# A change to a kernel

A Trainium2 kernel in Tile for eight cores. Each change is traced through the code before it is run; then its result is given, and at the end why.

## The inputs

From the reference program:

~~~python
kernel_name = 'mk_perceiver_d1_seqx_r2_6412f3'
~~~

The reference program's inputs, by name, type and shape, before any split over the cores:

~~~text
x: bfloat16 [1, 512, 1024]
ctx_512: bfloat16 [1, 8192, 256]
L0_xattn_Wq: bfloat16 [1024, 1024]
L0_xattn_Wkv_expand: bfloat16 [2048, 256]
L0_xattn_Wout: bfloat16 [1024, 1024]
L0_attn_w_gate: bfloat16 [5632, 1024]
L0_attn_norm_gate: bfloat16 [1024]
L0_attn_w_down: bfloat16 [1024, 2816]
L0_attn_norm_down: bfloat16 [2816]
L0_ffn_rms_weight: bfloat16 [1024]
L0_ffn_router_w: bfloat16 [1024, 8]
L0_ffn_w_gate: bfloat16 [8, 1024, 512]
L0_ffn_w_up: bfloat16 [8, 1024, 512]
L0_ffn_w_down: bfloat16 [8, 512, 1024]
L0_ffn_sw_gate: bfloat16 [1024, 512]
L0_ffn_sw_up: bfloat16 [1024, 512]
L0_ffn_sw_down: bfloat16 [512, 1024]
~~~

## The kernel

This version passes the check below.

~~~python
from concourse import mybir
import concourse.bass as bass
from concourse.masks import make_identity
BF = mybir.dt.bfloat16
F32 = mybir.dt.float32
I32 = mybir.dt.int32
ALU = mybir.AluOpType
ACT = mybir.ActivationFunctionType
AX = mybir.AxisListType
G = [list(range(8))]
MAGIC = 12582912.0
ALL = ("core_a", "core_b", "hbm")
CAP = 32
MAN = {mybir.EngineType.PE, mybir.EngineType.DVE, mybir.EngineType.Activation, mybir.EngineType.SP}
def input_shard_spec():
    return {
        "L0_xattn_Wq": (ALL, None),
        "L0_xattn_Wout": (ALL, None),
        "L0_attn_w_down": (None, ALL),
        "L0_attn_norm_down": (ALL,),
    }
def bcast(ap, p):
    return bass.AP(ap.tensor, ap.offset, [[0, p]] + [list(d) for d in ap.ap])
def kernel(tc, ins, outs):
    nc = tc.nc
    pid = nc.sync.partition_id()
    pid_a = nc.scalar.partition_id()
    V, A, T, PL = nc.vector, nc.scalar, nc.tensor, nc.gpsimd
    share = {
        "gn": ("gn", 1), "yb": ("gn", 1),
        "probs": ("R", 1), "yr": ("R", 1),
        "woT": ("W", 1), "xa": ("W", 1),
        "pT": ("J", 1),
        "xT": ("A", 1), "qnT": ("A", 1), "wab": ("WAB", 1), "wdab": ("WAB", 1), "swg": ("WAB", 1),
        "xt": ("xt", 1), "swd": ("xt", 1), "wqc": ("wqc", 1), "z2": ("wqc", 1), "wq": ("wq", 1), "zr": ("wq", 1), "junk": ("junk", 1), "x3": ("junk", 1), "er": ("A", 1), "sd": ("J", 1), "eb": ("gn", 1),
        "fe_g": ("eg", 1), "eg": ("eg", 1), "fe_u": ("eu", 1), "eu": ("eu", 1), "fe_d": ("ed", 1), "ed": ("ed", 1),
    }
    with tc.sbuf_pool(name="sb", bufs=1) as sb, tc.psum_pool(name="ps", bufs=1) as ps:
        def S(name, shape, dt=BF):
            tag, bufs = share.get(name, (name, 1))
            return sb.tile(shape, dt, name=name, tag=tag, bufs=bufs)
        def SB(name, shape, dt, tag, bufs=2):
            return sb.tile(shape, dt, name=name, tag=tag, bufs=bufs)
        def P(name, shape=None, dt=F32, tag="mm", bufs=5):
            return ps.tile(shape or [128, 512], dt, name=name, tag=tag, bufs=bufs)
        def PT(name, shape):
            return ps.tile(shape, BF, name=name, tag="tp", bufs=2)
        def exch(dst, src, pat, kind, stream=None):
            with tc.collective(replica_groups=G, shared_outs=[dst], sems=1, stream=stream) as cc:
                (r,) = cc.sems
                inc = cc.remote_dma_broadcast_einops(dst, src, remote_sem=r, **{kind: pat})
                cc.wait_inc(r, inc, acquire=[dst])
        def after(inst, dep):
            tc.add_manual_dep(
                inst.ins, dep.ins.name,
                mybir.DependencyInfo(mybir.DependencyClass.Sync, mybir.DependencyReason.DATA),
                reason="hold the load",
            )
        def load(out, in_, dep=None, eng=None):
            i = (eng or nc.sync).dma_start(out=out, in_=in_)
            if dep is not None:
                after(i, dep)
            return i
        lo, hi = slice(0, 64), slice(64, 128)
        halves = (lo, hi)
        region = tc.manual_schedule(engines=MAN)
        region.__enter__()
        zb = S("zb", [128, 512])
        V.memset(zb[:], 0.0)
        def warm(n):
            p = P("warm")
            for _ in range(n):
                T.matmul(p[:], lhsT=zb[:, :128], rhs=zb[:], start=True, stop=True)
        wq = S("wq", [128, 1024])
        load(wq[:], ins["L0_xattn_Wq"][:, :])
        xs = S("xs", [128, 512])
        for h in range(2):
            load(xs[halves[h], :], ins["x"][0][bass.ds(pid_a * 64, 64), 512 * h : 512 * h + 512], eng=nc.scalar)
        dum = S("dum", [1, 1], F32)
        A.activation(dum[:], zb[:1, :1], ACT.Exp)
        ctx = S("ctx", [128, 4, 256])
        load(ctx[:], ins["ctx_512"][0, 0:512, :].rearrange("(a p) f -> p a f", p=128))
        xt = S("xt", [128, 4, 1024])
        load(xt[:, 3, :], ins["x"][0][384:512, :])
        wkv = S("wkv", [128, 2, 256])
        load(wkv[:], ins["L0_xattn_Wkv_expand"].rearrange("(j r) f -> r j f", j=2)[bass.ds(pid * 128, 128), :, :])
        for i in (2, 1, 0):
            load(xt[:, i, :], ins["x"][0][128 * i : 128 * i + 128, :])
        wo = S("wo", [128, 1024])
        load(wo[:], ins["L0_xattn_Wout"][:, :])
        gn = S("gn", [128, 6, 1024])
        wg_in = ins["L0_attn_w_gate"]
        def load_gn(h, part, dep=None):
            r0 = pid * 352 + 2816 * h
            if part == 0:
                load(gn[:, 3 * h : 3 * h + 2, :], wg_in[bass.ds(r0, 256), :].rearrange("(a p) f -> p a f", p=128), dep)
            else:
                load(gn[:96, 3 * h + 2, :], wg_in[bass.ds(r0 + 256, 96), :], dep)
        identf = S("identf", [128, 128], F32)
        make_identity(nc, identf[:])
        ident = S("ident", [128, 128])
        V.tensor_copy(ident[:], identf[:])
        magic = S("magic", [128, 1], F32)
        PL.memset(magic[:], MAGIC)
        mhalf = S("mhalf", [128, 4], F32)
        PL.memset(mhalf[:], -0.5)
        phalf = S("phalf", [128, 4], F32)
        PL.memset(phalf[:], 0.5)
        def power(name, in_ap, n, e):
            o = S(name, [128, n], F32)
            PL.tensor_tensor(out=o[:], in0=in_ap, in1=e[:, :n], op=ALU.pow)
            return o
        def lnstats(name, src):
            st = S(name + "_st", [128, 12], F32)
            V.bn_stats(st[:, 0:6], src)
            V.tensor_copy(st[lo, 6:12], st[hi, 0:6])
            V.tensor_copy(st[hi, 6:12], st[lo, 0:6])
            mv = S(name + "_mv", [128, 2], F32)
            V.bn_aggr(mv[:], st[:])
            return mv
        def transpose_halves(name, src):
            pt = PT(name + "_p", [128, 4, 2, 64])
            for kk in range(4):
                T.transpose(pt[:, kk].rearrange("p h i -> p (h i)"), src[:, 128 * kk : 128 * kk + 128], ident[:])
            o = S(name, [128, 8, 64])
            V.tensor_copy(o[:].rearrange("p (h kk) i -> p kk h i", h=2), pt[:])
            return o
        zf = S("zf", [128, 128], F32)
        PL.memset(zf[:], 0.0)
        maskf = S("maskf", [128, 128], F32)
        PL.affine_select(out=maskf[:], in_=zf[:], pattern=[[-1, 128]], compare_op=ALU.is_ge, fill=-1e30, base=0, channel_multiplier=1)
        mask = S("mask", [128, 128])
        PL.tensor_copy(mask[:], maskf[:])
        onesf = S("onesf", [128, 128], F32)
        PL.memset(onesf[:], 1.0)
        ones = S("ones", [128, 128])
        PL.memset(ones[:], 1.0)
        trif = S("trif", [64, 64], F32)
        PL.affine_select(out=trif[:], in_=onesf[:64, :64], pattern=[[1, 64]], compare_op=ALU.is_gt, fill=0.0, base=0, channel_multiplier=-1)
        tri = S("tri", [64, 64])
        PL.tensor_copy(tri[:], trif[:])
        iota = S("iota", [128, CAP], F32)
        PL.iota(iota[:], pattern=[[1, CAP]], base=0, channel_multiplier=0, allow_small_or_imprecise_dtypes=True)
        mod16 = S("mod16", [128, 16], F32)
        V.tensor_reduce(out=mod16[:], in_=identf[:].rearrange("q (r p) -> q p r", p=16), axis=AX.X, op=ALU.add)
        sel = S("sel", [128, 4, 64])
        PL.memset(sel[:], 0.0)
        for t in range(4):
            PL.tensor_copy(sel[:, t, t::4], mod16[:])
        rsx = S("rsx", [64, 8, 1], F32)
        rsq = S("rsq", [128, 4, 1], F32)
        ln1_st = S("ln1_st", [128, 12], F32)
        mv1 = S("mv1", [128, 2], F32)
        v1 = S("v1", [128, 1], F32)
        warm(7)
        junk = S("junk", [128, 512])
        wqm = S("wqm", [128, 1], F32)
        V.tensor_reduce(out=wqm[:], in_=wq[:], axis=AX.X, op=ALU.add)
        wqc = S("wqc", [128, 1024])
        got_q = V.tensor_scalar(wqc[:], wq[:], 1024.0, wqm[:], op0=ALU.mult, op1=ALU.subtract)
        def evac2(dst, pt, n):
            i = V.tensor_copy(dst[:, : n // 2], pt[:, : n // 2])
            A.copy(dst[:, n // 2 :], pt[:, n // 2 :])
            return i
        U16 = mybir.dt.uint16
        ctxT = S("ctxT", [128, 2, 512])
        wqT = S("wqT", [128, 8, 128])
        wkvT = S("wkvT", [128, 2, 2, 128])
        xT = S("xT", [128, 4, 8, 128])
        qT = S("qT", [128, 512])
        kT = S("kT", [128, 512])
        vv = S("vv", [128, 4, 128])
        probs = S("probs", [128, 2, 4, 512])
        nmx = S("nmx", [128, 8], F32)
        nmb = S("nmb", [128, 8], F32)
        ssum = S("ssum", [128, 8], F32)
        rsum = S("rsum", [128, 8], F32)
        dia = S("dia", [128, 8, 128])
        pT = S("pT", [128, 2, 4, 512])
        wab = S("wab", [128, 6, 1024])
        po = P("po", tag="acc", bufs=1)
        pabs = P("pabs")
        st = {}
        def tr_ctx():
            pt = PT("ctxT_p", [128, 2, 512])
            for k in range(2):
                for a in range(4):
                    T.transpose(pt[:, k, 128 * a : 128 * a + 128], ctx[:, a, 128 * k : 128 * k + 128], ident[:])
            evac2(ctxT, pt, 2)
        marks = []
        def tr_rows(name, dst, src, full=False):
            pt = PT(name, [128, 8, 128])
            for k in range(8):
                T.transpose(pt[:, k, :], src[:, 128 * k : 128 * k + 128], ident[:])
            if full:
                V.tensor_copy(dst, pt[:])
            else:
                marks.append(evac2(dst, pt, 8))
        def tr_wkv():
            pt = PT("wkvT_p", [128, 2, 2, 128])
            for k in range(2):
                for j in range(2):
                    T.transpose(pt[:, k, j, :], wkv[:, j, 128 * k : 128 * k + 128], ident[:])
            V.tensor_copy(wkvT[:], pt[:])
        def tr_x(i):
            tr_rows(f"xT_p{i}", xT[:, i], xt[:, i, :], full=(i <= 1))
        def q_pe(i):
            st["q", i] = P(f"pq{i}", [128, 128])
            for k in range(8):
                T.matmul(st["q", i][:], lhsT=wqT[:, k, :], rhs=xT[:, i, k, :], start=(k == 0), stop=(k == 7))
        def q_ev(i):
            pq = st["q", i]
            V.tensor_copy(qT[:, 128 * i : 128 * i + 128], pq[:])
        def s_pe(i):
            n = 128 * (i + 1)
            for h in range(2):
                hp = halves[h]
                if i > 0:
                    st["bank", h] = P(f"s{h}{i}")
                p_s = st["bank", h] if i > 0 else st["bank", h][:, 256:384]
                T.matmul(p_s[:, :n], lhsT=qT[hp, 128 * i : n], rhs=kT[hp, 0:n], start=True, stop=False)
                T.matmul(p_s[:, n - 128 : n], lhsT=ident[:], rhs=mask[:], start=False, stop=True)
                st["s", i, h] = p_s
        def mx(i):
            n = 128 * (i + 1)
            for h in range(2):
                c = 2 * i + h
                V.tensor_reduce(out=nmx[:, c : c + 1], in_=st["s", i, h][:, :n], axis=AX.X, op=ALU.max, negate=True)
            if i == 3:
                V.tensor_copy(rsq[lo], rsx[:, 0::2])
                V.tensor_copy(rsq[hi], rsx[:, 1::2])
            V.tensor_scalar_mul(nmb[:, 2 * i : 2 * i + 2], nmx[:, 2 * i : 2 * i + 2], rsq[:, i, :])
        def ex(i):
            n = 128 * (i + 1)
            for h in range(2):
                c = 2 * i + h
                A.activation(probs[:, h, i, :n], st["s", i, h][:, :n], ACT.Exp, bias=nmb[:, c : c + 1], scale=rsq[:, i, :], accum_out=ssum[:, c : c + 1])
        def rc(i):
            V.reciprocal(rsum[:, 2 * i : 2 * i + 2], ssum[:, 2 * i : 2 * i + 2])
            for h in range(2):
                c = 2 * i + h
                V.tensor_scalar(dia[:, c, :], ident[:], rsum[:, c : c + 1], None, op0=ALU.mult)
        def tp_pe(i):
            for h in range(2):
                c = 2 * i + h
                if h == 0 or i > 1:
                    bank = P(f"pt{h}{i}")
                p_t = bank if i > 1 else bank[:, 256 * h : 256 * h + 256]
                for j in range(i + 1):
                    T.matmul(p_t[:, 128 * j : 128 * j + 128], lhsT=probs[:, h, i, 128 * j : 128 * j + 128], rhs=dia[:, c, :], start=True, stop=True)
                st["t", i, h] = p_t
        def ev_p(i):
            n = 128 * (i + 1)
            if i > 0:
                A.copy(pT[:, 0, i, :n], st["t", i, 0][:, :n])
            else:
                V.tensor_copy(pT[:, 0, i, :n], st["t", i, 0][:, :n])
            A.copy(pT[:, 1, i, :n], st["t", i, 1][:, :n])
        def p_v(i):
            for j in range(i + 1):
                for h in range(2):
                    T.matmul(po[halves[h], 128 * i : 128 * i + 128], lhsT=vv[:, j, 64 * h : 64 * h + 64], rhs=pT[:, h, i, 128 * j : 128 * j + 128], start=(j == 0), stop=(j == i))
        def abs_and(i):
            p = 96 if i % 3 == 2 else 128
            V.tensor_scalar(wab[:p, i, :].bitcast(U16), gn[:p, i, :].bitcast(U16), 0x7FFF, None, op0=ALU.bitwise_and)
        def abs_pe(i):
            p = 96 if i % 3 == 2 else 128
            for c in range(2):
                T.matmul(pabs[:], lhsT=ones[:p, :], rhs=wab[:p, i, 512 * c : 512 * c + 512], start=(i == 0 and c == 0), stop=(i == 5 and c == 1))
        tr_ctx()
        V.bn_stats(ln1_st[:, 0:6], xs[:])
        tr_rows("wqT_p", wqT, wqc)
        V.tensor_copy(ln1_st[lo, 6:12], ln1_st[hi, 0:6])
        V.tensor_copy(ln1_st[hi, 6:12], ln1_st[lo, 0:6])
        tr_x(3)
        V.bn_aggr(mv1[:], ln1_st[:])
        V.tensor_scalar(v1[:], mv1[:, 1:2], 1e-5, 64.0 * 2.0**20, op0=ALU.add, op1=ALU.mult)
        rs1 = power("rs1", v1[:], 1, mhalf)
        exch(rsx[:], rs1[:64], "R p f -> S p R f", "repeat")
        tr_wkv()
        for h in range(2):
            for part in range(2):
                if h + part == 0:
                    load_gn(h, part, marks[1])
        q_pe(3)
        q_ev(3)
        pk = P("pk")
        for k in range(2):
            T.matmul(pk[:], lhsT=wkvT[:, k, 0, :], rhs=ctxT[:, k, :], start=(k == 0), stop=(k == 1))
        A.copy(kT[:], pk[:])
        tr_x(2)
        for h in range(2):
            for part in range(2):
                if h + part > 0:
                    load_gn(h, part, marks[2])
        s_pe(3)
        mx(3)
        for j in (2, 5):
            PL.memset(gn[96:128, j, :], 0.0)
        woT_l = S("woT_l", [128, 8, 128])
        pt = PT("woT_p", [128, 8, 128])
        for k in range(8):
            T.transpose(pt[:, k, :], wo[:, 128 * k : 128 * k + 128], ident[:])
        A.copy(woT_l[:], pt[:])
        woT = S("woT", [128, 8, 8, 128])
        exch(woT[:], woT_l[:], "R p k o -> S p R k o", "repeat")
        ex(3)
        q_pe(2)
        q_ev(2)
        tr_x(1)
        s_pe(2)
        mx(2)
        pv = P("pv", [128, 4, 128])
        for a in range(4):
            for k in range(2):
                T.matmul(pv[:, a, :], lhsT=ctxT[:, k, 128 * a : 128 * a + 128], rhs=wkvT[:, k, 1, :], start=(k == 0), stop=(k == 1))
        A.copy(vv[:], pv[:])
        ex(2)
        q_pe(1)
        q_ev(1)
        rc(3)
        tr_x(0)
        s_pe(1)
        mx(1)
        tp_pe(3)
        q_pe(0)
        q_ev(0)
        warm(2)
        ev_p(3)
        ex(1)
        rc(2)
        s_pe(0)
        mx(0)
        ex(0)
        tp_pe(2)
        warm(1)
        abs_and(0)
        ev_p(2)
        abs_and(1)
        rc(1)
        p_v(3)
        abs_pe(0)
        tp_pe(1)
        abs_and(2)
        ev_p(1)
        abs_pe(1)
        rc(0)
        p_v(2)
        tp_pe(0)
        ev_p(0)
        abs_and(3)
        abs_pe(2)
        p_v(1)
        p_v(0)
        at = S("at", [128, 8, 64])
        V.tensor_copy(at[:], po[:].rearrange("p (s t) -> p s t", s=8))
        aT = S("aT", [128, 8, 64])
        exch(aT[:], at[:], "R p S t -> S p R t", "rearrange")
        for i in (4, 5):
            abs_and(i)
        for i in range(3, 6):
            abs_pe(i)
        wst = S("wst", [128, 1], F32)
        A.activation(junk[:, :512], pabs[:], ACT.Copy, accum_out=wst[:])
        wsta = S("wsta", [128, 8], F32)
        exch(wsta[:], wst[:], "R p f -> S p (R f)", "repeat")
        A.activation(dum[:], zb[:1, :1], ACT.Silu)
        def wmean(name, allsum, n):
            s = S(name + "_s", [128, 1], F32)
            V.tensor_reduce(out=s[:], in_=allsum[:], axis=AX.X, op=ALU.add)
            m = S(name + "_m", [128, 3], F32)
            V.tensor_scalar(m[:, 0:1], s[:], 1.0 / n, 1e-5, op0=ALU.mult, op1=ALU.max)
            V.reciprocal(m[:, 1:2], m[:, 0:1])
            V.tensor_scalar_mul(m[:, 2:3], m[:, 0:1], -1.0)
            return m
        def tern_clip(w, m):
            return V.tensor_scalar(w, w, m[:, 2:3], m[:, 0:1], op0=ALU.max, op1=ALU.min)
        def tern_round(w, m):
            V.tensor_scalar(w, w, m[:, 1:2], 192.0, op0=ALU.mult, op1=ALU.add)
        wmg = wmean("wmg", wsta, 5632 * 1024)
        gnA, gnB = gn[:, :, 0:512], gn[:, :, 512:1024]
        region.__exit__(None, None, None)
        region = tc.manual_schedule(engines=MAN | {mybir.EngineType.Pool})
        region.__enter__()
        x2 = S("x2", [128, 512], F32)
        py = P("py", tag="acc", bufs=1)
        for k in range(8):
            for h in range(2):
                got_at = T.matmul(py[halves[h], :], lhsT=aT[:, k, :], rhs=woT[:, 4 * h : 4 * h + 4, k, :], start=(k == 0), stop=(k == 7))
        V.tensor_add(x2[:], py[:], xs[:])
        ngb = S("ngb", [128, 512])
        for h in range(2):
            load(ngb[halves[h], :], bcast(ins["L0_attn_norm_gate"][512 * h : 512 * h + 512], 64), got_q)
        wdn = S("wdn", [128, 8, 352])
        wdab = S("wdab", [128, 8, 352])
        load(wdn[:], ins["L0_attn_w_down"].rearrange("(a p) f -> p a f", p=128), got_at)
        ndb = S("ndb", [128, 352])
        load(ndb[:], bcast(ins["L0_attn_norm_down"][:], 128), got_at)
        rwb = S("rwb", [128, 512])
        for h in range(2):
            load(rwb[halves[h], :], bcast(ins["L0_ffn_rms_weight"][512 * h : 512 * h + 512], 64), got_at)
        rtw = S("rtw", [128, 8, 8])
        load(rtw[:], ins["L0_ffn_router_w"].rearrange("(a p) e -> p a e", p=128), got_at)
        eg = S("eg", [128, 8, 512])
        load(eg[:], ins["L0_ffn_w_gate"][bass.ds(pid, 1)].rearrange("o (a p) f -> p (o a) f", p=128), got_at)
        mv2 = lnstats("ln2", x2[:])
        v2 = S("v2", [128, 1], F32)
        PL.tensor_scalar(v2[:], mv2[:, 1:2], 1.0 + 1e-8, 1e-13, op0=ALU.mult, op1=ALU.add)
        sq2 = power("sq2", v2[:], 1, phalf)
        fl2 = S("fl2", [128, 1], F32)
        PL.tensor_scalar(fl2[:], sq2[:], 1e-5, 0.0, op0=ALU.mult, op1=ALU.add)
        c2 = power("c2", v2[:], 1, mhalf)
        z2 = S("z2", [128, 512], F32)
        V.scalar_tensor_tensor(out=z2[:], in0=x2[:], scalar=mv2[:, 0:1], in1=ngb[:], op0=ALU.subtract, op1=ALU.mult)
        am2 = S("am2", [128, 2], F32)
        V.tensor_reduce(out=am2[:, 0:1], in_=z2[:], axis=AX.X, op=ALU.max, apply_absolute_value=True)
        V.tensor_copy(am2[lo, 1:2], am2[hi, 0:1])
        V.tensor_copy(am2[hi, 1:2], am2[lo, 0:1])
        am2m = S("am2m", [128, 1], F32)
        V.tensor_max(am2m[:], am2[:, 0:1], am2[:, 1:2])
        a2 = S("a2", [128, 1], F32)
        V.tensor_scalar(a2[:], am2m[:], fl2[:], 1.0 / 127.0, op0=ALU.max, op1=ALU.mult)
        sc2 = S("sc2", [128, 1], F32)
        V.reciprocal(sc2[:], a2[:])
        zr = S("zr", [128, 512], F32)
        V.tensor_scalar(zr[:], z2[:], sc2[:], MAGIC, op0=ALU.mult, op1=ALU.add)
        qn = S("qn", [128, 512])
        V.tensor_scalar_sub(qn[:], zr[:], MAGIC)
        qnT_l = transpose_halves("qnT_l", qn)
        qnT = S("qnT", [128, 8, 8, 64])
        exch(qnT[:], qnT_l[:], "R p k t -> S p k R t", "repeat")
        wsd = S("wsd", [128, 1], F32)
        A.activation(wdab[:], wdn[:], ACT.Abs, accum_out=wsd[:])
        warm(5)
        dq1 = S("dq1", [64, 1], F32)
        V.tensor_mul(dq1[:], a2[:64], c2[:64])
        tern_clip(gnA, wmg)
        pwd = P("pwd", [128, 1])
        T.matmul(pwd[:], lhsT=onesf[:], rhs=wsd[:], start=True, stop=True)
        wsd2 = S("wsd2", [128, 1], F32)
        A.copy(wsd2[:], pwd[:])
        wsda = S("wsda", [128, 8], F32)
        exch(wsda[:], wsd2[:], "R p f -> S p (R f)", "repeat")
        pdq = P("pdq", [16, 4])
        for t in range(4):
            T.matmul(pdq[:, t : t + 1], lhsT=identf[:64, t:64:4], rhs=dq1[:], start=True, stop=True)
        tern_round(gnA, wmg)
        dq16 = S("dq16", [16, 4], F32)
        V.tensor_copy(dq16[:], pdq[:])
        dqx = S("dqx", [128, 4], F32)
        exch(dqx[:], dq16[:], "R p t -> S (R p) t", "repeat")
        got_b = tern_clip(gnB, wmg)
        tern_round(gnB, wmg)
        gT = S("gT", [128, 8, 2, 352])
        def gate_T(k):
            pt = PT(f"gT_p{k}", [128, 2, 352])
            for h in range(2):
                for j in range(3):
                    n = 128 if j < 2 else 96
                    T.transpose(pt[:, h, 128 * j : 128 * j + n], gn[:n, 3 * h + j, 128 * k : 128 * k + 128], ident[:n, :n])
            if k in (5, 7):
                V.tensor_scalar_add(gT[:, k, :, :], pt[:], -192.0)
            else:
                A.activation(gT[:, k, :, :], pt[:], ACT.Copy, bias=-192.0)
        for k in range(8):
            gate_T(k)
        wmd = wmean("wmd", wsda, 2816 * 1024)
        tern_clip(wdn[:], wmd)
        tern_round(wdn[:], wmd)
        dqa = S("dqa", [128, 4], F32)
        hw = S("hw", [128, 4, 352], F32)
        fst = S("fst", [128, 4, 2], F32)
        fsa = S("fsa", [128, 4, 8, 2], F32)
        s3 = S("s3", [128, 4], F32)
        dq3 = S("dq3", [128, 4], F32)
        hqT = S("hqT", [128, 4, 3, 128])
        hq = S("hq", [128, 4, 352])
        yb = S("yb", [128, 4, 1024])
        yr = S("yr", [128, 4, 1024])
        marks.clear()
        dT = S("dT", [128, 3, 1024])
        def down_T(j):
            n = 128 if j < 2 else 96
            pt = PT(f"dT_p{j}", [128, 1024])
            for a in range(8):
                T.transpose(pt[:n, 128 * a : 128 * a + 128], wdn[:, a, 128 * j : 128 * j + n], ident[:])
            if j == 1:
                V.tensor_scalar_add(dT[:n, j, :], pt[:n, :], -192.0)
            else:
                A.activation(dT[:n, j, :], pt[:n, :], ACT.Copy, bias=-192.0)
        def ffn1(t):
            pg = P(f"pg{t}", [128, 352])
            pu = P(f"pu{t}", [128, 352])
            for k in range(8):
                l = qnT[:, k, :, :].rearrange("p r t -> p (r t)")[:, t::4]
                mm = T.matmul(pg[:], lhsT=l, rhs=gT[:, k, 0, :], start=(k == 0), stop=(k == 7))
                if k == 0:
                    marks.append(mm)
                T.matmul(pu[:], lhsT=l, rhs=gT[:, k, 1, :], start=(k == 0), stop=(k == 7))
            return pg, pu
        def post1(t, pg, pu):
            sg = SB(f"sg{t}", [128, 352], F32, "sg")
            A.activation(sg[:], pg[:], ACT.Silu, scale=dqa[:, t : t + 1])
            hh = SB(f"hh{t}", [128, 352], F32, "hh")
            V.scalar_tensor_tensor(out=hh[:], in0=pu[:], scalar=dqa[:, t : t + 1], in1=sg[:], op0=ALU.mult, op1=ALU.mult)
            jk = SB(f"jk{t}", [128, 352], BF, "jk")
            A.activation(jk[:], hh[:], ACT.Square, accum_out=fst[:, t, 0:1])
            V.tensor_mul(hw[:, t, :], hh[:], ndb[:])
            V.tensor_reduce(out=fst[:, t, 1:2], in_=hw[:, t, :], axis=AX.X, op=ALU.max, apply_absolute_value=True)
        def send_stats(t0, t1):
            exch(fsa[:, t0:t1], fst[:, t0:t1], "R p t f -> S p t R f", "repeat")
        def stats_a(t0, t1):
            n = t1 - t0
            ssq = S(f"ssq{t0}", [128, n], F32)
            V.tensor_reduce(out=ssq[:], in_=fsa[:, t0:t1, :, 0], axis=AX.X, op=ALU.add)
            v3 = S(f"v3{t0}", [128, n], F32)
            V.tensor_scalar(v3[:], ssq[:], 1.0 / 2816, 1e-8, op0=ALU.mult, op1=ALU.add)
            st["r3", t0] = power(f"r3{t0}", v3[:], n, mhalf)
            st["v3", t0] = v3
            amx = S(f"amx{t0}", [128, n], F32)
            V.tensor_reduce(out=amx[:], in_=fsa[:, t0:t1, :, 1], axis=AX.X, op=ALU.max)
            st["amx", t0] = amx
        def stats_b(t0, t1):
            n = t1 - t0
            v3, r3, amx = st["v3", t0], st["r3", t0], st["amx", t0]
            sq3 = S(f"sq3{t0}", [128, n], F32)
            V.scalar_tensor_tensor(out=sq3[:], in0=v3[:], scalar=1e-5 / 127.0, in1=r3[:], op0=ALU.mult, op1=ALU.mult)
            a3 = S(f"a3{t0}", [128, n], F32)
            V.scalar_tensor_tensor(out=a3[:], in0=amx[:], scalar=1.0 / 127.0, in1=sq3[:], op0=ALU.mult, op1=ALU.max)
            V.reciprocal(s3[:, t0:t1], a3[:])
            V.scalar_tensor_tensor(out=dq3[:, t0:t1], in0=a3[:], scalar=wmd[:, 0:1], in1=r3[:], op0=ALU.mult, op1=ALU.mult)
        def quant(t, on_act):
            hr = SB(f"hr{t}", [128, 352], F32, "hr")
            if on_act:
                A.activation(hr[:], hw[:, t, :], ACT.Identity, scale=s3[:, t : t + 1], bias=magic[:])
            else:
                V.tensor_scalar(hr[:], hw[:, t, :], s3[:, t : t + 1], MAGIC, op0=ALU.mult, op1=ALU.add)
            return V.tensor_scalar_sub(hq[:, t, :], hr[:], MAGIC)
        def tr_h(t):
            pt = PT(f"hq_p{t}", [128, 3, 128])
            for j in range(3):
                n = 128 if j < 2 else 96
                T.transpose(pt[:n, j, :], hq[:, t, 128 * j : 128 * j + n], ident[:])
            st["h", t] = pt
        def ev_h(t):
            pt = st["h", t]
            A.copy(hqT[:, t, 0:2, :], pt[:, 0:2, :])
            V.tensor_copy(hqT[:96, t, 2, :], pt[:96, 2, :])
        def ffn2(t):
            for hf in range(2):
                pd = P(f"pd{t}{hf}")
                for j in range(3):
                    n = 128 if j < 2 else 96
                    T.matmul(pd[:], lhsT=hqT[:n, t, j, :], rhs=dT[:n, j, 512 * hf : 512 * hf + 512], start=(j == 0), stop=(j == 2))
                o = yb[:, t, 512 * hf : 512 * hf + 512]
                if hf == 0:
                    A.mul(o, pd[:], dq3[:, t : t + 1])
                else:
                    V.tensor_scalar_mul(o, pd[:], dq3[:, t : t + 1])
        def send_y(t0, t1):
            exch(yr[:, t0:t1], yb[:, t0:t1], "R (S p) t f -> S (R p) t f", "rearrange")
        p0 = ffn1(0)
        V.tensor_scalar_mul(dqa[:], dqx[:], wmg[:, 0:1])
        post1(0, *p0)
        for j in range(3):
            down_T(j)
        p1 = ffn1(1)
        post1(1, *p1)
        send_stats(0, 2)
        p2 = ffn1(2)
        post1(2, *p2)
        stats_a(0, 2)
        send_stats(2, 3)
        p3 = ffn1(3)
        warm(6)
        stats_b(0, 2)
        post1(3, *p3)
        send_stats(3, 4)
        quant(0, True)
        quant(1, True)
        tr_h(0)
        tr_h(1)
        stats_a(2, 3)
        ev_h(0)
        ev_h(1)
        stats_b(2, 3)
        got_q2 = quant(2, False)
        ffn2(0)
        tr_h(2)
        ev_h(2)
        ffn2(1)
        send_y(0, 2)
        stats_a(3, 4)
        stats_b(3, 4)
        quant(3, False)
        ffn2(2)
        tr_h(3)
        ev_h(3)
        ffn2(3)
        send_y(2, 4)
        eu = S("eu", [128, 8, 512])
        euv = ins["L0_ffn_w_up"][bass.ds(pid, 1)].rearrange("o (a p) f -> p (o a) f", p=128)
        edv = ins["L0_ffn_w_down"][bass.ds(pid, 1)].rearrange("o (a p) f -> p (o a) f", p=128)
        load(eu[:], euv, got_b)
        ed = S("ed", [128, 4, 1024])
        load(ed[:], edv, got_b)
        swg = S("swg", [128, 8, 512])
        load(swg[:], ins["L0_ffn_sw_gate"].rearrange("(a p) f -> p a f", p=128), got_b)
        swu = S("swu", [128, 8, 512])
        load(swu[:], ins["L0_ffn_sw_up"].rearrange("(a p) f -> p a f", p=128), got_q2)
        x3 = S("x3", [128, 512], F32)
        pz = P("pz", tag="acc", bufs=1)
        for t in range(4):
            for h in range(2):
                T.matmul(pz[halves[h], :], lhsT=sel[:, t, :], rhs=yr[:, t, 512 * h : 512 * h + 512], start=(t == 0), stop=(t == 3))
        got_x3 = V.tensor_add(x3[:], pz[:], x2[:])
        warm(7)
        swd = S("swd", [128, 4, 1024])
        load(swd[:], ins["L0_ffn_sw_down"].rearrange("(a p) f -> p a f", p=128), got_x3)
        mv3 = lnstats("ln3", x3[:])
        v4 = S("v4", [128, 1], F32)
        PL.tensor_scalar(v4[:], mv3[:, 1:2], 1.0 + 1e-6, 1e-11, op0=ALU.mult, op1=ALU.add)
        c3 = power("c3", v4[:], 1, mhalf)
        z3 = S("z3", [128, 512])
        V.scalar_tensor_tensor(out=z3[:], in0=x3[:], scalar=mv3[:, 0:1], in1=rwb[:], op0=ALU.subtract, op1=ALU.mult)
        hT = transpose_halves("hT", z3)
        hn = S("hn", [128, 512])
        V.tensor_scalar_mul(hn[:], z3[:], c3[:])
        plg = P("plg", [128, 8])
        for k in range(8):
            for h in range(2):
                T.matmul(plg[halves[h], :], lhsT=hT[:, k, :], rhs=rtw[:, k, :], start=(k == 0), stop=(k == 7))
        lg = S("lg", [128, 8], F32)
        V.tensor_scalar_mul(lg[:], plg[:], c3[:])
        l8 = S("l8", [128, 8], F32)
        V.max(l8[:], lg[:])
        mk = S("mk", [128, 8])
        V.tensor_scalar(mk[:], lg[:], l8[:, 1:2], None, op0=ALU.is_ge)
        prk = P("prk", [128, 8])
        for h in range(2):
            T.matmul(prk[halves[h], :], lhsT=tri[:], rhs=mk[:64, :], start=True, stop=True)
        rk = S("rk", [128, 8], F32)
        V.scalar_tensor_tensor(out=rk[:], in0=mk[:], scalar=-1000.0, in1=prk[:], op0=ALU.mult, op1=ALU.add)
        V.tensor_scalar_add(rk[:], rk[:], 1000.0)
        pm_ = S("pmat", [128, 8, CAP])
        V.tensor_tensor(
            out=pm_[:],
            in0=iota[:].unsqueeze(1).to_broadcast([128, 8, CAP]),
            in1=rk[:].unsqueeze(2).to_broadcast([128, 8, CAP]),
            op=ALU.is_equal,
        )
        sd = S("sd", [128, 8, 8, CAP])
        for kp in range(4):
            pdsp = P(f"pdsp{kp}", [128, 2, 8, CAP])
            for kk in range(2):
                k = 2 * kp + kk
                h, c = k // 4, k % 4
                T.matmul(pdsp[:, kk], lhsT=hn[halves[h], 128 * c : 128 * c + 128], rhs=pm_[halves[h], :, :], start=True, stop=True)
            o = sd[:, :, 2 * kp : 2 * kp + 2, :].rearrange("p e k s -> p k e s")
            if kp % 2 == 0:
                V.tensor_copy(o, pdsp[:])
            else:
                A.copy(o, pdsp[:])
        rd = S("rd", [128, 8, 8, CAP])
        exch(rd[:], sd[:], "R p S k s -> S p R k s", "rearrange")
        def gu_pe(name, wg, wu):
            p = P(name)
            for k in range(8):
                T.matmul(p[lo, :], lhsT=hT[:, k, :], rhs=wg[:, k, :], start=(k == 0), stop=(k == 7))
                T.matmul(p[hi, :], lhsT=hT[:, k, :], rhs=wu[:, k, :], start=(k == 0), stop=(k == 7))
            return p
        def gu_act(name, p):
            g = SB(name + "g", [64, 512], F32, "lgu_g", 1)
            A.activation(g[:], p[lo, :], ACT.Silu, scale=c3[:64])
            hh = SB(name + "h", [64, 512], BF, "lgu_h", 1)
            V.scalar_tensor_tensor(out=hh[:], in0=p[hi, :], scalar=c3[64:128], in1=g[:], op0=ALU.mult, op1=ALU.mult)
            return hh
        def local_down(name, hh, wd):
            pt = PT(name + "_p", [128, 4, 64])
            for f in range(4):
                T.transpose(pt[:, f, :], hh[:, 128 * f : 128 * f + 128], ident[:64, :64])
            hhT = SB(name + "T", [128, 4, 64], BF, "lgu_T", 1)
            V.tensor_copy(hhT[:], pt[:])
            p = P(name)
            for f in range(4):
                for h in range(2):
                    T.matmul(p[halves[h], :], lhsT=hhT[:, f, :], rhs=wd[:, f, 512 * h : 512 * h + 512], start=(f == 0), stop=(f == 3))
            return p
        psh = gu_pe("psh", swg, swu)
        dl = S("dl", [128, 1], F32)
        V.tensor_sub(dl[:], l8[:, 0:1], l8[:, 1:2])
        th = S("th", [128, 1], F32)
        A.activation(th[:], dl[:], ACT.Tanh, scale=0.5)
        w1 = S("w1", [128, 1], F32)
        V.tensor_scalar(w1[:], th[:], 0.5, 0.5, op0=ALU.mult, op1=ALU.add)
        w2 = S("w2", [128, 1], F32)
        V.tensor_scalar(w2[:], th[:], -0.5, 0.5, op0=ALU.mult, op1=ALU.add)
        wa = S("wa", [128, 8], F32)
        V.tensor_scalar(wa[:], lg[:], l8[:, 0:1], w1[:], op0=ALU.is_equal, op1=ALU.mult)
        wb = S("wb", [128, 8], F32)
        V.tensor_scalar(wb[:], lg[:], l8[:, 1:2], w2[:], op0=ALU.is_equal, op1=ALU.mult)
        V.tensor_add(wa[:], wa[:], wb[:])
        pw = S("pw", [64, 8, CAP])
        V.tensor_tensor(out=pw[:], in0=pm_[:64], in1=wa[:64].unsqueeze(2).to_broadcast([64, 8, CAP]), op=ALU.mult)
        wov = S("wov", [128, 8], F32)
        V.scalar_tensor_tensor(out=wov[:], in0=rk[:], scalar=CAP - 0.5, in1=wa[:], op0=ALU.is_gt, op1=ALU.mult)
        ovc = S("ovc", [64, 1], F32)
        V.tensor_reduce(out=ovc[:], in_=wov[:64], axis=AX.X, op=ALU.max)
        V.tensor_scalar(ovc[:], ovc[:], 0.0, None, op0=ALU.is_gt)
        shh = gu_act("psh", psh)
        he = S("he", [128, 4, 8 * CAP])
        x4 = S("x4", [128, 512], F32)
        for f in range(4):
            pe_ = P(f"pe{f}", [128, 2, 8 * CAP])
            for k in range(8):
                T.matmul(pe_[:, 0, :], lhsT=eg[:, k, 128 * f : 128 * f + 128], rhs=rd[:, :, k, :], start=(k == 0), stop=(k == 7))
            for k in range(8):
                T.matmul(pe_[:, 1, :], lhsT=eu[:, k, 128 * f : 128 * f + 128], rhs=rd[:, :, k, :], start=(k == 0), stop=(k == 7))
            sg = SB(f"esg{f}", [128, 8 * CAP], BF, "esg")
            A.activation(sg[:], pe_[:, 0, :], ACT.Silu)
            V.tensor_mul(he[:, f, :], pe_[:, 1, :], sg[:])
            if f == 1:
                ptw = PT("ptw", [128, 2, 64])
                for a in range(2):
                    T.transpose(ptw[:, a, :], pw[:].rearrange("p e s -> p (e s)")[:, a::2], ident[:64, :64])
                pwT = S("pwT", [128, 2, 64])
                V.tensor_copy(pwT[:], ptw[:])
                pov = P("pov", [1, 1])
                T.matmul(pov[:], lhsT=ovc[:], rhs=onesf[:64, 0:1], start=True, stop=True)
                ovi = S("ovi", [1, 1], I32)
                V.tensor_copy(ovi[:], pov[:])
        eb = S("eb", [128, 2, 2, 512])
        er = S("er", [128, 2, 2, 512])
        for hf in range(2):
            cs = slice(512 * hf, 512 * hf + 512)
            for a in range(2):
                pd = P(f"md{a}{hf}")
                for f in range(4):
                    T.matmul(pd[:], lhsT=he[:, f, a::2], rhs=ed[:, f, cs], start=(f == 0), stop=(f == 3))
                if a == 0:
                    A.copy(eb[:, hf, a, :], pd[:])
                else:
                    V.tensor_copy(eb[:, hf, a, :], pd[:])
            exch(er[:, hf], eb[:, hf], "R (S p) a d -> S (R p) a d", "rearrange")
        psd = local_down("psd", shh, swd)
        V.tensor_add(x4[:], psd[:], x3[:])
        n_over = nc.values_load(ovi[:1, :1], min_val=0, max_val=64)
        with tc.If(n_over > 0, name="over"):
            for e in range(8):
                feg = S("fe_g", [128, 8, 512])
                load(feg[:], ins["L0_ffn_w_gate"][e].rearrange("(a p) f -> p a f", p=128))
                feu = S("fe_u", [128, 8, 512])
                load(feu[:], ins["L0_ffn_w_up"][e].rearrange("(a p) f -> p a f", p=128))
                fed = S("fe_d", [128, 4, 1024])
                load(fed[:], ins["L0_ffn_w_down"][e].rearrange("(a p) f -> p a f", p=128))
                fh = gu_act(f"fgu{e}", gu_pe(f"fgu{e}", feg, feu))
                pf = local_down(f"fdn{e}", fh, fed)
                V.scalar_tensor_tensor(out=x4[:], in0=pf[:], scalar=wov[:, e : e + 1], in1=x4[:], op0=ALU.mult, op1=ALU.add)
        pc = P("pc", tag="acc", bufs=1)
        xo = S("xo", [128, 512])
        xa = S("xa", [128, 8, 512])
        for h in range(2):
            for a in range(2):
                T.matmul(pc[halves[h], :], lhsT=pwT[:, a, :], rhs=er[:, h, a, :], start=(a == 0), stop=(a == 1))
            V.tensor_add(xo[halves[h]], pc[halves[h]], x4[halves[h]])
            exch(xa[halves[h]], xo[halves[h]], "R p f -> S p R f", "repeat")
            load(outs[0][0][:, 512 * h : 512 * h + 512].rearrange("(r p) f -> p r f", p=64), xa[halves[h]], eng=nc.sync if h == 0 else nc.scalar)
        region.__exit__(None, None, None)
~~~

## The check

Each version is built for the chip and then run in the instruction-level simulator with its race detector on. The run must end, and the outputs must be finite and agree with the reference within bounds. A version can fail by a data race, a semaphore race, a deadlock, NaN or inf, wrong values, a read of memory that it has not written, or a refusal by the build. The simulator fills memory that was never written with NaN and refuses most reads of bytes that still belong to an earlier tile. Tile gives a tile its slot at its first write; tiles of one tag take their slots in the order in which the code first writes them, while other ready work may be reordered; a deadlock over slots is found when the kernel is built.

## Change 1, to the kernel above

~~~diff
--- before.py
+++ after.py
@@ -30,8 +30,8 @@
         "gn": ("gn", 1), "yb": ("gn", 1),
         "probs": ("R", 1), "yr": ("R", 1),
         "woT": ("W", 1), "xa": ("W", 1),
-        "pT": ("J", 1),
-        "xT": ("A", 1), "qnT": ("A", 1), "wab": ("WAB", 1), "wdab": ("WAB", 1), "swg": ("WAB", 1),
+        "pT": ("J", 1), "zf": ("hn", 1), "maskf": ("z3", 1),
+        "xT": ("A", 1), "qx": ("A", 1), "wab": ("WAB", 1), "wdab": ("WAB", 1), "swg": ("WAB", 1),
         "xt": ("xt", 1), "swd": ("xt", 1), "wqc": ("wqc", 1), "z2": ("wqc", 1), "wq": ("wq", 1), "zr": ("wq", 1), "junk": ("junk", 1), "x3": ("junk", 1), "er": ("A", 1), "sd": ("J", 1), "eb": ("gn", 1),
         "fe_g": ("eg", 1), "eg": ("eg", 1), "fe_u": ("eu", 1), "eu": ("eu", 1), "fe_d": ("ed", 1), "ed": ("ed", 1),
     }
@@ -81,6 +81,7 @@
         ctx = S("ctx", [128, 4, 256])
         load(ctx[:], ins["ctx_512"][0, 0:512, :].rearrange("(a p) f -> p a f", p=128))
         xt = S("xt", [128, 4, 1024])
+        ngb = S("ngb", [128, 512])
         load(xt[:, 3, :], ins["x"][0][384:512, :])
         wkv = S("wkv", [128, 2, 256])
         load(wkv[:], ins["L0_xattn_Wkv_expand"].rearrange("(j r) f -> r j f", j=2)[bass.ds(pid * 128, 128), :, :])
@@ -143,6 +144,11 @@
         PL.iota(iota[:], pattern=[[1, CAP]], base=0, channel_multiplier=0, allow_small_or_imprecise_dtypes=True)
         mod16 = S("mod16", [128, 16], F32)
         V.tensor_reduce(out=mod16[:], in_=identf[:].rearrange("q (r p) -> q p r", p=16), axis=AX.X, op=ALU.add)
+        mine8 = S("mine8", [128, 8], F32)
+        V.tensor_reduce(out=mine8[:], in_=identf[:].rearrange("q (r p) -> q r p", p=16), axis=AX.X, op=ALU.add)
+        rep4 = S("rep4", [64, 4, 128], F32)
+        for t in range(4):
+            PL.tensor_copy(rep4[:, t, :].rearrange("i (r j) -> i r j", r=8), identf[:64, t:64:4].unsqueeze(1).to_broadcast([64, 8, 16]))
         sel = S("sel", [128, 4, 64])
         PL.memset(sel[:], 0.0)
         for t in range(4):
@@ -158,6 +164,8 @@
         V.tensor_reduce(out=wqm[:], in_=wq[:], axis=AX.X, op=ALU.add)
         wqc = S("wqc", [128, 1024])
         got_q = V.tensor_scalar(wqc[:], wq[:], 1024.0, wqm[:], op0=ALU.mult, op1=ALU.subtract)
+        for h in range(2):
+            load(ngb[halves[h], :], bcast(ins["L0_attn_norm_gate"][512 * h : 512 * h + 512], 64), got_q)
         def evac2(dst, pt, n):
             i = V.tensor_copy(dst[:, : n // 2], pt[:, : n // 2])
             A.copy(dst[:, n // 2 :], pt[:, n // 2 :])
@@ -210,7 +218,7 @@
                 T.matmul(st["q", i][:], lhsT=wqT[:, k, :], rhs=xT[:, i, k, :], start=(k == 0), stop=(k == 7))
         def q_ev(i):
             pq = st["q", i]
-            V.tensor_copy(qT[:, 128 * i : 128 * i + 128], pq[:])
+            return V.tensor_copy(qT[:, 128 * i : 128 * i + 128], pq[:])
         def s_pe(i):
             n = 128 * (i + 1)
             for h in range(2):
@@ -317,7 +325,17 @@
         A.copy(vv[:], pv[:])
         ex(2)
         q_pe(1)
-        q_ev(1)
+        hold = q_ev(1)
+        wdn = S("wdn", [128, 8, 352])
+        wdab = S("wdab", [128, 8, 352])
+        load(wdn[:], ins["L0_attn_w_down"].rearrange("(a p) f -> p a f", p=128), hold)
+        ndb = S("ndb", [128, 352])
+        load(ndb[:], bcast(ins["L0_attn_norm_down"][:], 128), hold)
+        rwb = S("rwb", [128, 512])
+        for h in range(2):
+            load(rwb[halves[h], :], bcast(ins["L0_ffn_rms_weight"][512 * h : 512 * h + 512], 64), hold)
+        rtw = S("rtw", [128, 8, 8])
+        load(rtw[:], ins["L0_ffn_router_w"].rearrange("(a p) e -> p a e", p=128), hold)
         rc(3)
         tr_x(0)
         s_pe(1)
@@ -353,7 +371,9 @@
         p_v(1)
         p_v(0)
         at = S("at", [128, 8, 64])
-        V.tensor_copy(at[:], po[:].rearrange("p (s t) -> p s t", s=8))
+        got_at = V.tensor_copy(at[:], po[:].rearrange("p (s t) -> p s t", s=8))
+        eg = S("eg", [128, 8, 512])
+        load(eg[:], ins["L0_ffn_w_gate"][bass.ds(pid, 1)].rearrange("o (a p) f -> p (o a) f", p=128), got_at)
         aT = S("aT", [128, 8, 64])
         exch(aT[:], at[:], "R p S t -> S p R t", "rearrange")
         for i in (4, 5):
@@ -367,7 +387,7 @@
         A.activation(dum[:], zb[:1, :1], ACT.Silu)
         def wmean(name, allsum, n):
             s = S(name + "_s", [128, 1], F32)
-            V.tensor_reduce(out=s[:], in_=allsum[:], axis=AX.X, op=ALU.add)
+            V.tensor_reduce(out=s[:], in_=allsum, axis=AX.X, op=ALU.add)
             m = S(name + "_m", [128, 3], F32)
             V.tensor_scalar(m[:, 0:1], s[:], 1.0 / n, 1e-5, op0=ALU.mult, op1=ALU.max)
             V.reciprocal(m[:, 1:2], m[:, 0:1])
@@ -376,8 +396,7 @@
         def tern_clip(w, m):
             return V.tensor_scalar(w, w, m[:, 2:3], m[:, 0:1], op0=ALU.max, op1=ALU.min)
         def tern_round(w, m):
-            V.tensor_scalar(w, w, m[:, 1:2], 192.0, op0=ALU.mult, op1=ALU.add)
-        wmg = wmean("wmg", wsta, 5632 * 1024)
+            return V.tensor_scalar(w, w, m[:, 1:2], 192.0, op0=ALU.mult, op1=ALU.add)
         gnA, gnB = gn[:, :, 0:512], gn[:, :, 512:1024]
         region.__exit__(None, None, None)
         region = tc.manual_schedule(engines=MAN | {mybir.EngineType.Pool})
@@ -386,23 +405,18 @@
         py = P("py", tag="acc", bufs=1)
         for k in range(8):
             for h in range(2):
-                got_at = T.matmul(py[halves[h], :], lhsT=aT[:, k, :], rhs=woT[:, 4 * h : 4 * h + 4, k, :], start=(k == 0), stop=(k == 7))
-        V.tensor_add(x2[:], py[:], xs[:])
-        ngb = S("ngb", [128, 512])
-        for h in range(2):
-            load(ngb[halves[h], :], bcast(ins["L0_attn_norm_gate"][512 * h : 512 * h + 512], 64), got_q)
-        wdn = S("wdn", [128, 8, 352])
-        wdab = S("wdab", [128, 8, 352])
-        load(wdn[:], ins["L0_attn_w_down"].rearrange("(a p) f -> p a f", p=128), got_at)
-        ndb = S("ndb", [128, 352])
-        load(ndb[:], bcast(ins["L0_attn_norm_down"][:], 128), got_at)
-        rwb = S("rwb", [128, 512])
-        for h in range(2):
-            load(rwb[halves[h], :], bcast(ins["L0_ffn_rms_weight"][512 * h : 512 * h + 512], 64), got_at)
-        rtw = S("rtw", [128, 8, 8])
-        load(rtw[:], ins["L0_ffn_router_w"].rearrange("(a p) e -> p a e", p=128), got_at)
-        eg = S("eg", [128, 8, 512])
-        load(eg[:], ins["L0_ffn_w_gate"][bass.ds(pid, 1)].rearrange("o (a p) f -> p (o a) f", p=128), got_at)
+                T.matmul(py[halves[h], :], lhsT=aT[:, k, :], rhs=woT[:, 4 * h : 4 * h + 4, k, :], start=(k == 0), stop=(k == 7))
+        got_x2 = V.tensor_add(x2[:], py[:], xs[:])
+        eu = S("eu", [128, 8, 512])
+        load(eu[:], ins["L0_ffn_w_up"][bass.ds(pid, 1)].rearrange("o (a p) f -> p (o a) f", p=128), got_x2)
+        ql = S("ql", [128, 9, 64])
+        qlf = ql[:, 8, 0:16].bitcast(F32)
+        wsd = S("wsd", [128, 1], F32)
+        A.activation(wdab[:], wdn[:], ACT.Abs, accum_out=wsd[:])
+        V.memset(ql[:, 8, :], 0.0)
+        pwd = P("pwd", [128, 1])
+        T.matmul(pwd[:], lhsT=onesf[:], rhs=wsd[:], start=True, stop=True)
+        A.copy(qlf[:, 4:5], pwd[:])
         mv2 = lnstats("ln2", x2[:])
         v2 = S("v2", [128, 1], F32)
         PL.tensor_scalar(v2[:], mv2[:, 1:2], 1.0 + 1e-8, 1e-13, op0=ALU.mult, op1=ALU.add)
@@ -426,48 +440,53 @@
         V.tensor_scalar(zr[:], z2[:], sc2[:], MAGIC, op0=ALU.mult, op1=ALU.add)
         qn = S("qn", [128, 512])
         V.tensor_scalar_sub(qn[:], zr[:], MAGIC)
-        qnT_l = transpose_halves("qnT_l", qn)
-        qnT = S("qnT", [128, 8, 8, 64])
-        exch(qnT[:], qnT_l[:], "R p k t -> S p k R t", "repeat")
-        wsd = S("wsd", [128, 1], F32)
-        A.activation(wdab[:], wdn[:], ACT.Abs, accum_out=wsd[:])
-        warm(5)
         dq1 = S("dq1", [64, 1], F32)
         V.tensor_mul(dq1[:], a2[:64], c2[:64])
+        pqt = PT("qnT_p", [128, 4, 2, 64])
+        for kk in range(4):
+            T.transpose(pqt[:, kk].rearrange("p h i -> p (h i)"), qn[:, 128 * kk : 128 * kk + 128], ident[:])
+        pdq = P("pdq", [128, 4])
+        for t in range(4):
+            T.matmul(pdq[:, t : t + 1], lhsT=rep4[:, t, :], rhs=dq1[:], start=True, stop=True)
+        wmg = wmean("wmg", wsta[:], 5632 * 1024)
+        mkw = S("mkw", [128, 8], F32)
+        V.tensor_scalar_mul(mkw[:], mine8[:], wmg[:, 0:1])
+        V.tensor_copy(ql[:, 0:8, :].rearrange("p (h kk) i -> p kk h i", h=2), pqt[:])
+        V.tensor_copy(qlf[:, 0:4], pdq[:])
+        qx = S("qx", [128, 9, 8, 64])
+        qxf = qx[:, 8, :, 0:16].bitcast(F32)
+        exch(qx[:].bitcast(F32), ql[:].bitcast(F32), "R p k t -> S p k R t", "repeat")
+        warm(8)
         tern_clip(gnA, wmg)
-        pwd = P("pwd", [128, 1])
-        T.matmul(pwd[:], lhsT=onesf[:], rhs=wsd[:], start=True, stop=True)
-        wsd2 = S("wsd2", [128, 1], F32)
-        A.copy(wsd2[:], pwd[:])
-        wsda = S("wsda", [128, 8], F32)
-        exch(wsda[:], wsd2[:], "R p f -> S p (R f)", "repeat")
-        pdq = P("pdq", [16, 4])
-        for t in range(4):
-            T.matmul(pdq[:, t : t + 1], lhsT=identf[:64, t:64:4], rhs=dq1[:], start=True, stop=True)
-        tern_round(gnA, wmg)
-        dq16 = S("dq16", [16, 4], F32)
-        V.tensor_copy(dq16[:], pdq[:])
-        dqx = S("dqx", [128, 4], F32)
-        exch(dqx[:], dq16[:], "R p t -> S (R p) t", "repeat")
-        got_b = tern_clip(gnB, wmg)
+        got_b = tern_round(gnA, wmg)
+        ed = S("ed", [128, 4, 1024])
+        load(ed[:], ins["L0_ffn_w_down"][bass.ds(pid, 1)].rearrange("o (a p) f -> p (o a) f", p=128), got_b)
+        swg = S("swg", [128, 8, 512])
+        load(swg[:], ins["L0_ffn_sw_gate"].rearrange("(a p) f -> p a f", p=128), got_b)
+        swu = S("swu", [128, 8, 512])
+        load(swu[:], ins["L0_ffn_sw_up"].rearrange("(a p) f -> p a f", p=128), got_b)
+        tern_clip(gnB, wmg)
         tern_round(gnB, wmg)
         gT = S("gT", [128, 8, 2, 352])
         def gate_T(k):
-            pt = PT(f"gT_p{k}", [128, 2, 352])
+            pt = PT(f"gT_p{k}", [128, 2, 352]) if k % 2 == 0 else P(f"gT_p{k}", [128, 2, 352], BF)
             for h in range(2):
                 for j in range(3):
                     n = 128 if j < 2 else 96
                     T.transpose(pt[:, h, 128 * j : 128 * j + n], gn[:n, 3 * h + j, 128 * k : 128 * k + 128], ident[:n, :n])
-            if k in (5, 7):
+            if k in (2, 4, 6):
                 V.tensor_scalar_add(gT[:, k, :, :], pt[:], -192.0)
             else:
                 A.activation(gT[:, k, :, :], pt[:], ACT.Copy, bias=-192.0)
         for k in range(8):
             gate_T(k)
-        wmd = wmean("wmd", wsda, 2816 * 1024)
+        dqm = S("dqm", [128, 4, 8], F32)
+        V.tensor_tensor(out=dqm[:], in0=qxf[:, :, 0:4].rearrange("p r t -> p t r"), in1=mkw[:].unsqueeze(1).to_broadcast([128, 4, 8]), op=ALU.mult)
+        dqa = S("dqa", [128, 4], F32)
+        V.tensor_reduce(out=dqa[:], in_=dqm[:], axis=AX.X, op=ALU.add)
+        wmd = wmean("wmd", qxf[:, :, 4], 2816 * 1024)
         tern_clip(wdn[:], wmd)
         tern_round(wdn[:], wmd)
-        dqa = S("dqa", [128, 4], F32)
         hw = S("hw", [128, 4, 352], F32)
         fst = S("fst", [128, 4, 2], F32)
         fsa = S("fsa", [128, 4, 8, 2], F32)
@@ -492,7 +511,7 @@
             pg = P(f"pg{t}", [128, 352])
             pu = P(f"pu{t}", [128, 352])
             for k in range(8):
-                l = qnT[:, k, :, :].rearrange("p r t -> p (r t)")[:, t::4]
+                l = qx[:, k, :, :].rearrange("p r t -> p (r t)")[:, t::4]
                 mm = T.matmul(pg[:], lhsT=l, rhs=gT[:, k, 0, :], start=(k == 0), stop=(k == 7))
                 if k == 0:
                     marks.append(mm)
@@ -560,54 +579,40 @@
         def send_y(t0, t1):
             exch(yr[:, t0:t1], yb[:, t0:t1], "R (S p) t f -> S (R p) t f", "rearrange")
         p0 = ffn1(0)
-        V.tensor_scalar_mul(dqa[:], dqx[:], wmg[:, 0:1])
         post1(0, *p0)
-        for j in range(3):
-            down_T(j)
         p1 = ffn1(1)
         post1(1, *p1)
         send_stats(0, 2)
         p2 = ffn1(2)
         post1(2, *p2)
+        down_T(0)
+        p3 = ffn1(3)
         stats_a(0, 2)
-        send_stats(2, 3)
-        p3 = ffn1(3)
-        warm(6)
+        down_T(2)
+        down_T(1)
         stats_b(0, 2)
+        quant(0, True)
         post1(3, *p3)
-        send_stats(3, 4)
-        quant(0, True)
+        send_stats(2, 4)
         quant(1, True)
         tr_h(0)
+        ev_h(0)
+        ffn2(0)
         tr_h(1)
-        stats_a(2, 3)
-        ev_h(0)
         ev_h(1)
-        stats_b(2, 3)
-        got_q2 = quant(2, False)
-        ffn2(0)
+        ffn2(1)
+        stats_a(2, 4)
+        send_y(0, 2)
+        stats_b(2, 4)
+        quant(2, False)
+        quant(3, True)
         tr_h(2)
         ev_h(2)
-        ffn2(1)
-        send_y(0, 2)
-        stats_a(3, 4)
-        stats_b(3, 4)
-        quant(3, False)
         ffn2(2)
         tr_h(3)
         ev_h(3)
         ffn2(3)
         send_y(2, 4)
-        eu = S("eu", [128, 8, 512])
-        euv = ins["L0_ffn_w_up"][bass.ds(pid, 1)].rearrange("o (a p) f -> p (o a) f", p=128)
-        edv = ins["L0_ffn_w_down"][bass.ds(pid, 1)].rearrange("o (a p) f -> p (o a) f", p=128)
-        load(eu[:], euv, got_b)
-        ed = S("ed", [128, 4, 1024])
-        load(ed[:], edv, got_b)
-        swg = S("swg", [128, 8, 512])
-        load(swg[:], ins["L0_ffn_sw_gate"].rearrange("(a p) f -> p a f", p=128), got_b)
-        swu = S("swu", [128, 8, 512])
-        load(swu[:], ins["L0_ffn_sw_up"].rearrange("(a p) f -> p a f", p=128), got_q2)
         x3 = S("x3", [128, 512], F32)
         pz = P("pz", tag="acc", bufs=1)
         for t in range(4):
~~~

### Trace

1. The diff, hunk by hunk.
 - `share`: `zf` joins tag `hn`, `maskf` joins tag `z3`, and `qx` replaces `qnT` in tag `A`.
 - `ngb` is allocated and loaded early, held by `got_q`.
 - New Pool and V constants: `mine8` [128,8] and `rep4` [64,4,128].
 - `q_ev` returns its instruction. `wdn`, `ndb`, `rwb`, `rtw` load after `hold`, `eg` after the copy into `at`, `eu` after `got_x2`.
 - `wmean` takes an AP, and `wmg` moves down.
 - `ql` [128,9,64] and `qx` [128,9,8,64] carry the activations plus a float32 row 8. The exchanges `qnT`, `wsda`, `dqx` go away.
 - `ed`, `swg`, `swu` load after `got_b`, now the first `tern_round`.
 - Odd `gate_T` uses a bank of tag `mm`.
 - `dqa` is rebuilt from `dqm`. Stats go as (0,2) and (2,4), with new FFN ordering.

2. Shared tags. Is any first-write order reversed? `hn`: `zf` is written by `PL.memset` and last read by `affine_select`, and `hn` is written after `x3`. `z3`: `maskf` is last read by `PL.tensor_copy(mask[:], maskf[:])`, long before `z3`. `A` keeps the order xT, qx, er. `WAB` keeps wab (`abs_and(0)`), wdab (`ACT.Abs`), swg (load). Allocating `wdab` before `wab` is written is harmless, since the slot comes at first write.

3. SBUF space, since growth meets a tight pool. Bytes per partition, rounded to 32.
 - `zb` through `gn`, without `ngb`: 29728. Through `phalf`: 30592. Tags `hn` and `z3`, 1024 each: 32640. `mask` through `mod16`: 34240. `mine8` 32 and `rep4` 2048: 36320. `sel` through `v1`: 37024.
 - `junk`, `wqm`, `wqc`, `ctxT`, `wqT`, `wkvT`: 46272. `A` is now 9×8×64×2 = 9216: 55488. qT, kT, vv, R, the four softmax columns, dia, J, WAB: 89408.
 - rs1, woT_l, W 16384: 107872. wdn, ndb, rwb, rtw, ngb, at, aT: 118432. eg, wst, wsta, x2, eu, ql 1152: 138080. LN2 smalls, qn, dq1, wmg, mkw: 139616.
 - ed, swu, gT 11264: 167264. dqm, dqa, wmd, hw, fst, fsa, s3, dq3: 173472. hqT, hq, dT: 185504. sg, hh, jk, hr: 195360. Stats, now two groups: 195744.
 - LN3 through pmat: 197568. rd, lgu tags: 205248. Router smalls, pw, wov, ovc: 206016. he, x4, esg, pwT, ovi, xo: 212448.
 The Trainium skill's SBUF page leaves about 208 KiB, about 212,800 bytes, on trn2. That leaves about 400 bytes. Separate `zf` and `maskf` would have added 1024 and overflowed; the new shares close this narrowly.

4. Is every byte of `ql` written before the exchange? Row 8: `V.memset(ql[:, 8, :], 0.0)` covers 64 bf16. `qlf` views the first 16 as eight float32; `A.copy(qlf[:, 4:5], pwd[:])` fills column 4 and `V.tensor_copy(qlf[:, 0:4], pdq[:])` fills 0 to 3. Rows 0 to 7 come from `pqt`, whose four transposes cover [4,2,64]. No byte is left unwritten. A's write after V's memset is an overlap that Tile orders; the only requirement is that it compares bytes across the bitcast.

5. Exchange shapes. `ql[:].bitcast(F32)` is [128,9,32] and `qx[:].bitcast(F32)` is [128,9,8,32], which match "R p k t -> S p k R t". `qxf = qx[:, 8, :, 0:16].bitcast(F32)` is [128,8,8] with a contiguous last dim; columns 0:4 and 4 are in range. The copy changes no dtype between source and destination.

6. Does the new scale equal the old? `rep4[i,t,16r+j]` is identf[i, t+4j], so `pdq[16r+j,t]` = dq1[4j+t] for every r. After the exchange `qxf[p,R,t]` is core R's dq1[4(p%16)+t]. `mine8[q,r]` is 1 only for r = q//16. Row 0 takes R=0, token t; row 70 takes R=4, token 24+t; row 127 takes R=7, token 60+t. The matmul's rows, `(r t)` at `t::4`, number 16R+j: the same. `mkw` brings in `wmg`, as the removed multiply did. `wmd` sums column 4 over eight cores, the old `wsda` sum.

7. Matmul legality. `rep4` has K=64, M=128, N=1, both operands float32 from partition 0. Each `start=True` clears the bank's bits, not data, and each column is one shot, so earlier columns stay. Pool reads only SBUF in the `rep4` copies: [64,1,16] broadcast to [64,8,16].

8. PSUM: mm 5 + acc 1 + tp 2 = 8 banks. Odd gate tiles are 2×352×2 = 1408 bytes, one bank. Runs of 128 or 96 bf16 are even and start on 4 bytes, so each transpose element lands at its own address. Evacuation: A takes 0,1,3,5,7, V takes 2,4,6. T's gT4 needs gT0's slot (A), gT6 needs gT2's (V); both evacuations precede on their queues.

9. Deadlock over the reordered FFN? T: ffn1(2), down_T(0), ffn1(3), down_T(2), down_T(1), tr_h(0). `pu2` needs the bank of `pg0`, read by the first Silu. dT1 follows dT2 in `tp`, and hq0 needs dT2's slot, freed by A. V waits in `stats_a(0, 2)` before evacuating dT1; that exchange needs only post1(0) and post1(1) on each core. V's `quant(0)` precedes its part of `post1(3)`, which needs only ffn1(3), already ahead of tr_h(0). `hr2` needs the `hr0` read by V's earlier subtraction. No cycle appears.

10. Held loads on SP. `hold`, `got_at`, `got_x2`, `got_b` all depend only on earlier program text: `got_x2` on the aT and woT exchanges, `got_b` on wmg and the wsta exchange. `swg` waits for `wdab`, written before the qx exchange. Blocking SP there cannot hold back a producer that comes earlier.

11. Removed waits and names. The old `got_at` hold protected no reused slot for wdn, ndb, rwb, rtw or eg, because each has its own first use. `got_q2`, `euv`, `edv`, `wsda`, `dqx` have no remaining reader. `send_stats(2, 4)` follows post1(3), so both fst columns exist; `stats_b(2, 4)` finds its keys. `wdn` is clipped after `wmd`, which needs the sum read from it by `ACT.Abs`.

12. Weighing: no access was found unordered or unwritten. The tightest point is space, closed by about 400 bytes through `"zf": ("hn", 1), "maskf": ("z3", 1)`. The riskiest new access is the read of row 8 through `qxf` after a bitcast exchange, closed by `cc.wait_inc(r, inc, acquire=[dst])`. The forecast is a pass, with a build refusal over space as the leading alternative.

Verdict before the run: it passes the check (chance of passing: 79 in 100).

### Result

The version passed the check.

## Why change 1 passed

A near version produced NaN or inf:

~~~text
concourse.bass_interp.WorkerFailure: Worker process crashed during simulation: 2 (exit code 1), 6 (exit code 1)
Worker 2 raised bass_rust.NonfiniteError: ql_553 has 16 nan elements, 0.021701388888888888%
(The other workers' errors are in this exception's `raised`, and on stderr.)
~~~

From that version to this one:

~~~diff
--- before.py
+++ after.py
@@ -456,5 +456,5 @@
         qx = S("qx", [128, 9, 8, 64])
         qxf = qx[:, 8, :, 0:16].bitcast(F32)
-        exch(qx[:], ql[:], "R p k t -> S p k R t", "repeat")
+        exch(qx[:].bitcast(F32), ql[:].bitcast(F32), "R p k t -> S p k R t", "repeat")
         warm(8)
         tern_clip(gnA, wmg)
~~~

The easiest place to break is row 8 of `ql`: float32 scales, written through `qlf`, inside a tile that `S` makes BF by default. The near version sent `exch(qx[:], ql[:], ...)`, so the simulator examined float32 halves as bf16 elements. The low half of a sound float32 is arbitrary mantissa bits and can look like a bf16 NaN.

The message fits: 16 of 128×9×64 = 73728 elements is 0.0217%. `rep4` repeats each `dq1` value over eight groups of 16 partitions, so two unlucky values give 16. The `pwd` column is the same in all 128 partitions and would have given 128, so `dq1` is the likely source. Only workers 2 and 6 are named, as data-dependent bits would have it.

The passing line `exch(qx[:].bitcast(F32), ql[:].bitcast(F32), ...)` shows row 8 as the numbers it holds. Rows 0 to 7 also stay finite: a float32's exponent lies in the upper of its two halves, here a bf16 integer of quantized size. Later reads keep the types apart: `l = qx[:, k, :, :]` takes k below 8, and `qxf` reads row 8 as F32. The rule, that a copied element is checked in its access's dtype, is read from the message's element count together with the one line that differs: the tile `ql` is BF in both versions, and only the access changed. Both forms move the same bytes, so the near failure is the checker's; a chip run is not run.

The trace in hindsight. The outcome was reached without its deciding reason. Step 5 compared the shapes and closed on "The copy changes no dtype between source and destination", which holds equally for the near version that failed; it did not ask what the row-8 bits look like as bf16. Step 12 named row 8 as riskiest but closed it with the ordering line `cc.wait_inc(r, inc, acquire=[dst])`, which the near version also has. Recounted: step 3's 212448 bytes with about 400 left, and step 6's rows 0, 70 and 127, all hold. The pass settles step 4's open requirement about tracking bytes across the bitcast, and the space and slot doubts of steps 3 and 9, for the build and simulator.

To carry over. When float32 values are packed into a bf16 tile and exchanged, check which dtype the copy's access shows the simulator, and that every element, packed and native alike, is finite in that dtype.
